# A change to a kernel

A Trainium2 kernel in raw Bass. Each change is traced through the code before it is run; then its result is given, and at the end why.

## The inputs

From the reference program:

~~~python
kernel_name = 'mk_seq_preln_d1_jaxref_r8_2db59b'
_drawn_inputs = setup_inputs
def setup_inputs(seed: int=0):
    np.random.seed(seed)
    _w = jnp.asarray
    def _L0_attn_setup():
        import jax, jax.numpy as jnp
        import numpy as np
        EMBED_DIM = 128
        key = jax.random.key(seed)
        ks = jax.random.split(key, 9)
        B, S, D = (4, 512, EMBED_DIM)
        s = 1.0 / np.sqrt(D)
        inp = {'x': jax.random.normal(ks[0], (B, S, D), dtype=jnp.float32)}
        names = ['q', 'k', 'v', 'out']
        for i, n in enumerate(names):
            inp[f'w_{n}'] = jax.random.uniform(ks[1 + 2 * i], (D, D), jnp.float32, -s, s)
            inp[f'b_{n}'] = jax.random.uniform(ks[2 + 2 * i], (D,), jnp.float32, -s, s)
        return inp
    _L0_attn_in = _L0_attn_setup()
    def _L0_ffn_setup():
        import jax, jax.numpy as jnp
        import numpy as np
        B, S, H, I, E = (2, 512, 128, 64, 8)
        key = jax.random.key(seed)
        ks = jax.random.split(key, 5)
        scale_h = 1.0 / np.sqrt(H)
        scale_i = 1.0 / np.sqrt(I)
        return {'hidden_states': jax.random.normal(ks[0], (B, S, H), dtype=jnp.float32), 'gate_w': jax.random.normal(ks[1], (E, H), dtype=jnp.float32) * scale_h, 'w_gate': jax.random.normal(ks[2], (E, I, H), dtype=jnp.float32) * scale_h, 'w_up': jax.random.normal(ks[3], (E, I, H), dtype=jnp.float32) * scale_h, 'w_down': jax.random.normal(ks[4], (E, H, I), dtype=jnp.float32) * scale_i}
    _L0_ffn_in = _L0_ffn_setup()
    _d = {'L0_attn_x': _L0_attn_in['x'], 'L0_attn_w_q': _L0_attn_in['w_q'], 'L0_attn_b_q': _L0_attn_in['b_q'], 'L0_attn_w_k': _L0_attn_in['w_k'], 'L0_attn_b_k': _L0_attn_in['b_k'], 'L0_attn_w_v': _L0_attn_in['w_v'], 'L0_attn_b_v': _L0_attn_in['b_v'], 'L0_attn_w_out': _L0_attn_in['w_out'], 'L0_attn_b_out': _L0_attn_in['b_out'], 'L0_ffn_gate_w': _L0_ffn_in['gate_w'], 'L0_ffn_w_gate': _L0_ffn_in['w_gate'], 'L0_ffn_w_up': _L0_ffn_in['w_up'], 'L0_ffn_w_down': _L0_ffn_in['w_down']}
    _x0 = _d['L0_attn_x']
    _d['L0_attn_x'] = jax.random.normal(jax.random.fold_in(jax.random.key(seed), 1), (8, 256, 128), dtype=_x0.dtype)
    del _x0
    return _d
def setup_inputs(seed=0):
    import zlib
    import numpy as np
    out = dict(_drawn_inputs(seed))
    spreads = {}
    factors = {'L0_attn_b_q': 4.869, 'L0_attn_b_k': 8.0}
    for name, (base, spread) in spreads.items():
        noise = np.random.default_rng([zlib.crc32(name.encode()), seed]).standard_normal(out[name].shape)
        drawn = base * np.exp(spread * noise) if base else spread * noise
        out[name] = jnp.asarray(drawn.astype(out[name].dtype))
    for name, factor in factors.items():
        out[name] = (out[name] * factor).astype(out[name].dtype)
    return out
~~~

## The kernel

This version passes the check below.

~~~python
from contextlib import ExitStack
import concourse.bass as bass
from concourse import mybir
F32 = mybir.dt.float32
F32R = mybir.dt.float32r
BF16 = mybir.dt.bfloat16
ALU = mybir.AluOpType
ACT = mybir.ActivationFunctionType
AX_X = mybir.AxisListType.X
P = 128
D = 128
BATCHES, SEQ = 8, 256
EXPERTS, HIDDEN = 8, 64
BT = SEQ // P
TILES = BATCHES * BT
CHUNKS = EXPERTS * HIDDEN // P
PER_CHUNK = P // HIDDEN
SCALE = float(D) ** -0.5
EPS = 1e-5
PENALTY = -1e30
LOOPED = 3
AHEAD = 2 * BT
PAIRS = (BATCHES - LOOPED) // 2
WQ, WK, WV, WOT, BQ, BK, BV = 0, D, 2 * D, 3 * D, 4 * D, 4 * D + 1, 4 * D + 2
ATTN_COLS = 4 * D + 3
def layer_kernel(nc, x, attn_w, bo, gate_up_t, down_t, router_t, out):
    with ExitStack() as ctx:
        def sb(name, shape, dt=F32):
            return ctx.enter_context(nc.sbuf_tensor(name, shape, dt))
        def bank(name):
            return ctx.enter_context(nc.psum_tensor(name, [P, 512], F32))
        def sem(name):
            return ctx.enter_context(nc.semaphore(name))
        x_all = sb("x_all", [P, TILES, D])
        x_bias = sb("x_bias", [P, TILES, D])
        x_mid = sb("x_mid", [P, TILES, D])
        y_all = sb("y_all", [P, TILES, D])
        attn_sb = sb("attn_sb", [P, ATTN_COLS])
        bo_row = sb("bo_row", [1, D])
        gate_up = sb("gate_up", [P, 2, CHUNKS, P])
        gate_up_hi = sb("gate_up_hi", [P, 2, CHUNKS, P], F32R)
        gate_up_lo = sb("gate_up_lo", [P, 2, CHUNKS, P], F32R)
        down_w = sb("down_w", [P, CHUNKS, D])
        router_w = sb("router_w", [P, EXPERTS])
        ident = sb("ident", [P, P])
        ones = sb("ones", [P, P])
        bv_wide = sb("bv_wide", [P, P])
        bq_wide = sb("bq_wide", [P, P])
        prefer = sb("prefer", [P, BT, EXPERTS])
        penalty = sb("penalty", [EXPERTS, CHUNKS, PER_CHUNK, HIDDEN], BF16)
        scratch = sb("scratch", [1, 1])
        eps = sb("eps", [P, TILES])
        half_neg = sb("half_neg", [P, TILES])
        m_sb = sb("m_sb", [P, D])
        q_bias = sb("q_bias", [P, 1])
        vo_sb = sb("vo_sb", [P, D + 1])
        out_bias = sb("out_bias", [P, D])
        qk_bias = sb("qk_bias", [P, 1])
        stats1 = sb("stats1", [P, TILES, 6])
        mv1 = sb("mv1", [P, TILES, 2])
        rstd1 = sb("rstd1", [P, TILES])
        shift1 = sb("shift1", [P, TILES])
        xn = sb("xn", [P, 2, BT, D])
        xn_t = sb("xn_t", [P, 2, SEQ])
        q_t = sb("q_t", [P, 2, SEQ])
        vo = sb("vo", [P, 2, BT, D + 1])
        shift = sb("shift", [P, 2, BT])
        neg_max = sb("neg_max", [P, 2, BT])
        neg_max_less = sb("neg_max_less", [P, 2, BT])
        exp_bias = sb("exp_bias", [P, 2, BT])
        probs = sb("probs", [P, 2, BT, SEQ])
        row_sum = sb("row_sum", [P, 2, BT])
        row_inv = sb("row_inv", [P, 2, BT])
        probs_t = sb("probs_t", [P, 2, BT, SEQ])
        stats2 = sb("stats2", [P, 2, BT, 6])
        mv2 = sb("mv2", [P, 2, BT, 2])
        var2 = sb("var2", [P, 2, BT])
        rstd2 = sb("rstd2", [P, 2, BT])
        centred = sb("centred", [P, 2, BT, D])
        xm = sb("xm", [P, 2, BT, D])
        xm_t = sb("xm_t", [P, 2, SEQ])
        top = sb("top", [P, 2, BT])
        is_top = sb("is_top", [P, 2, BT, EXPERTS])
        ranked = sb("ranked", [P, 2, BT, EXPERTS])
        first = sb("first", [P, 2, BT])
        unrouted = sb("unrouted", [P, 2, BT, EXPERTS])
        exp_top = sb("exp_top", [P, 2, BT])
        exp_top1 = sb("exp_top1", [P, 2, BT])
        route_w = sb("route_w", [P, 2, BT])
        xs = sb("xs", [P, 2, BT, D])
        xs_hi = sb("xs_hi", [P, 2, SEQ], F32R)
        xs_lo = sb("xs_lo", [P, 2, SEQ], F32R)
        unrouted_t = sb("unrouted_t", [EXPERTS, 2, SEQ], BF16)
        hid_t = sb("hid_t", [P, 2, CHUNKS, SEQ])
        tanh_g = sb("tanh_g", [P, 2, SEQ])
        silu2 = sb("silu2", [P, 2, SEQ])
        turn_bank = bank("turn_bank")
        query_bank = bank("query_bank")
        score_bank = bank("score_bank")
        probs_bank = bank("probs_bank")
        attn_bank = bank("attn_bank")
        even_bank, odd_bank = bank("gate_up_even"), bank("gate_up_odd")
        down_bank = bank("down_bank")
        loop_banks = (even_bank, odd_bank, attn_bank, even_bank)
        wide_banks = (even_bank, odd_bank, score_bank, probs_bank)
        x_first_in, x_rest_in = sem("x_first_in"), sem("x_rest_in")
        attn_in, bo_in, gate_up_in, down_in, router_in = (
            sem("attn_in"), sem("bo_in"), sem("gate_up_in"), sem("down_in"), sem("router_in"))
        out_stored = sem("out_stored")
        filled, wide_set = sem("filled"), sem("wide_set")
        ident_set, penalty_set, prefer_set = sem("ident_set"), sem("penalty_set"), sem("prefer_set")
        m_multiplied, vo_w_multiplied, bias_multiplied = (
            sem("m_multiplied"), sem("vo_w_multiplied"), sem("bias_multiplied"))
        m_ready, vo_w_ready, bias_ready = sem("m_ready"), sem("vo_w_ready"), sem("bias_ready")
        split_hi, split_ready = sem("split_hi"), sem("split_ready")
        stats1_done, mv1_done, var1_done, rstd1_done, shift1_done = (
            sem("stats1_done"), sem("mv1_done"), sem("var1_done"), sem("rstd1_done"), sem("shift1_done"))
        xn_done, xn_turned, xn_t_ready = sem("xn_done"), sem("xn_turned"), sem("xn_t_ready")
        q_multiplied, q_ready = sem("q_multiplied"), sem("q_ready")
        vo_multiplied, vo_ready = sem("vo_multiplied"), sem("vo_ready")
        scored, max_done, less_done, bias_done, exp_done = (
            sem("scored"), sem("max_done"), sem("less_done"), sem("bias_done"), sem("exp_done"))
        shift_done, row_inv_done, x_bias_ready = sem("shift_done"), sem("row_inv_done"), sem("x_bias_ready")
        probs_turned, probs_t_ready = sem("probs_turned"), sem("probs_t_ready")
        attended, x_mid_done = sem("attended"), sem("x_mid_done")
        stats2_done, mv2_done, var2_done, rstd2_done, xm_done = (
            sem("stats2_done"), sem("mv2_done"), sem("var2_done"), sem("rstd2_done"), sem("xm_done"))
        centred_done = sem("centred_done")
        xm_turned, xm_t_ready = sem("xm_turned"), sem("xm_t_ready")
        logits_done, top_done, top_exp_done = sem("logits_done"), sem("top_done"), sem("top_exp_done")
        is_top_done, ranked_done, first_done, unrouted_done = (
            sem("is_top_done"), sem("ranked_done"), sem("first_done"), sem("unrouted_done"))
        exp_top1_done, route_w_done = sem("exp_top1_done"), sem("route_w_done")
        unrouted_turned, unrouted_t_ready = sem("unrouted_turned"), sem("unrouted_t_ready")
        xs_done, xs_turned, xs_hi_ready, xs_lo_ready = (
            sem("xs_done"), sem("xs_turned"), sem("xs_hi_ready"), sem("xs_lo_ready"))
        gate_up_done, tanh_done, silu_done, hid_done = (
            sem("gate_up_done"), sem("tanh_done"), sem("silu_done"), sem("hid_done"))
        down_done, y_done = sem("down_done"), sem("y_done")
        x_dram = x.rearrange("b (h p) d -> p (b h) d", p=P)
        out_dram = out.rearrange("b (h p) d -> p (b h) d", p=P)
        def batch_tiles(buffer, b):
            return buffer[:, bass.ds(b * BT, BT), :]
        def tile_of(buffer, b, t):
            return buffer[:, bass.ds(b * BT + t, 1), :].rearrange("p a d -> p (a d)")
        def cols(t, width=P):
            return slice(t * width, (t + 1) * width)
        block = ctx.enter_context(nc.Block())
        @block.sync
        def _(sp):
            sp.dma_start(x_all[:, 0:AHEAD, :], x_dram[:, 0:AHEAD, :]).then_inc(x_first_in, 16)
            sp.dma_start(x_all[:, AHEAD:TILES, :], x_dram[:, AHEAD:TILES, :]).then_inc(x_rest_in, 16)
            sp.dma_start(down_w[:, :, :], down_t.rearrange("(c p) d -> p c d", p=P)).then_inc(down_in, 16)
            with sp.Fori(0, BATCHES) as h:
                sp.wait_ge(y_done, h + 1)
                sp.dma_start(batch_tiles(out_dram, h), batch_tiles(y_all, h)).then_inc(out_stored, 16)
            sp.wait_ge(out_stored, 16 * BATCHES)
        @block.gpsimd
        def _(pool):
            nc.gpsimd.memset(ident[:, :], 0.0).then_inc(ident_set, 1)
            pool.wait_ge(ident_set, 1)
            nc.gpsimd.affine_select(out=ident[:, :], in_=ident[:, :], compare_op=ALU.not_equal, fill=1.0,
                                    base=0, pattern=[[-1, P]], channel_multiplier=1).then_inc(ident_set, 1)
            def inverse_std1(lo, hi, step):
                pool.wait_ge(mv1_done, hi)
                nc.gpsimd.tensor_tensor(rstd1[:, lo:hi], mv1[:, lo:hi, 1], eps[:, lo:hi], ALU.add
                                        ).then_inc(var1_done, 1)
                pool.wait_ge(var1_done, step)
                nc.gpsimd.tensor_tensor(rstd1[:, lo:hi], rstd1[:, lo:hi], half_neg[:, lo:hi], ALU.pow
                                        ).then_inc(rstd1_done, 1)
            def inverse_std2(j, p):
                pool.wait_ge(mv2_done, j + 1)
                nc.gpsimd.tensor_tensor(var2[:, p, :], mv2[:, p, :, 1], eps[:, 0:BT], ALU.add
                                        ).then_inc(var2_done, 1)
                pool.wait_ge(var2_done, j + 1)
                nc.gpsimd.tensor_tensor(rstd2[:, p, :], var2[:, p, :], half_neg[:, 0:BT], ALU.pow
                                        ).then_inc(rstd2_done, 1)
            def normalise2(j, p):
                def spread(v):
                    return v.rearrange("p (t a) -> p t a", a=1).broadcast_to([P, BT, D])
                nc.gpsimd.tensor_tensor(centred[:, p, :, :], batch_tiles(x_mid, j), spread(mv2[:, p, :, 0]),
                                        ALU.subtract).then_inc(centred_done, 1)
                pool.wait_ge(centred_done, j + 1)
                nc.gpsimd.tensor_tensor(xm[:, p, :, :], centred[:, p, :, :], spread(rstd2[:, p, :]),
                                        ALU.mult).then_inc(xm_done, 1)
            def add_bias(i):
                bias = out_bias[:, :].rearrange("p (a d) -> p a d", a=1).broadcast_to([P, BT, D])
                nc.gpsimd.tensor_tensor(batch_tiles(x_bias, i), batch_tiles(x_all, i), bias, ALU.add
                                        ).then_inc(x_bias_ready, 1)
            pool.wait_ge(filled, 3)
            inverse_std1(0, AHEAD, 1)
            nc.gpsimd.memset(penalty[:, :, :, :], 0.0).then_inc(penalty_set, 1)
            pool.wait_ge(penalty_set, 1)
            nc.gpsimd.affine_select(out=penalty[:, :, :, :], in_=penalty[:, :, :, :], compare_op=ALU.not_equal,
                                    fill=PENALTY, base=0,
                                    pattern=[[-PER_CHUNK, CHUNKS], [-1, PER_CHUNK], [0, HIDDEN]],
                                    channel_multiplier=1).then_inc(penalty_set, 1)
            nc.gpsimd.iota(prefer[:, :, :], pattern=[[0, BT], [-1, EXPERTS]], base=EXPERTS,
                           channel_multiplier=0, allow_small_or_imprecise_dtypes=True).then_inc(prefer_set, 1)
            inverse_std1(AHEAD, LOOPED * BT, 2)
            inverse_std1(LOOPED * BT, TILES, 3)
            pool.wait_ge(x_rest_in, 16)
            pool.wait_ge(bias_ready, 1)
            for b in range(LOOPED):
                add_bias(b)
            pool.wait_ge(split_hi, 1)
            nc.gpsimd.tensor_tensor(gate_up_lo[:, :, :, :], gate_up[:, :, :, :],
                                    gate_up_hi[:, :, :, :].bitcast(F32), ALU.subtract).then_inc(split_ready, 1)
            for b in range(LOOPED):
                inverse_std2(b, b % 2)
                normalise2(b, b % 2)
            with pool.Fori(0, PAIRS) as pair:
                for p in range(2):
                    add_bias(pair * 2 + (LOOPED + p))
                    inverse_std2(pair * 2 + (LOOPED + p), 1 - p)
                    normalise2(pair * 2 + (LOOPED + p), 1 - p)
            add_bias(BATCHES - 1)
            inverse_std2(BATCHES - 1, 1)
            normalise2(BATCHES - 1, 1)
        @block.scalar
        def _(act):
            act.dma_start(attn_sb[:, :], attn_w).then_inc(attn_in, 16)
            act.dma_start(bo_row[:, :], bo).then_inc(bo_in, 16)
            act.dma_start(gate_up[:, :, :, :], gate_up_t.rearrange("d (a c p) -> d a c p", a=2, p=P)
                          ).then_inc(gate_up_in, 16)
            act.dma_start(router_w[:, :], router_t).then_inc(router_in, 16)
            nc.scalar.preload_act_table(ACT.Exp)
            def keep_vo_product():
                product = odd_bank
                act.wait_ge(vo_w_multiplied, 1)
                nc.scalar.activation(vo_sb[:, 0:D], product[:, 0:D], ACT.Copy)
                nc.scalar.activation(vo_sb[:, D:D + 1], product[:, D:D + 1], ACT.Copy, scale=SCALE
                                     ).then_inc(vo_w_ready, 1)
            def keep_biases():
                products = even_bank
                act.wait_ge(bias_multiplied, 1)
                nc.scalar.activation(qk_bias[:, :], products[:, D:D + 1], ACT.Copy, scale=SCALE)
                nc.scalar.activation(out_bias[:, :], products[:, 0:D], ACT.Copy).then_inc(bias_ready, 1)
            def normalise1(i, p):
                for t in range(BT):
                    tile = bass.ds(i * BT + t, 1)
                    last = nc.scalar.activation(xn[:, p, t, :], tile_of(x_all, i, t), ACT.Identity,
                                                scale=rstd1[:, tile], bias=shift1[:, tile])
                last.then_inc(xn_done, 1)
            def keep_xn(i, p, source=turn_bank):
                act.wait_ge(xn_turned, i + 1)
                nc.scalar.activation(xn_t[:, p, :], source[:, 0:SEQ], ACT.Copy).then_inc(xn_t_ready, 1)
            def keep_q(i, p, source=query_bank):
                act.wait_ge(q_multiplied, i + 1)
                nc.scalar.activation(q_t[:, p, :], source[:, 0:SEQ], ACT.Identity, scale=SCALE,
                                     bias=q_bias[:, 0:1]).then_inc(q_ready, 1)
            def keep_vo(i, p, source=probs_bank):
                act.wait_ge(vo_multiplied, i + 1)
                nc.scalar.activation(vo[:, p, :, :],
                                     source[:, 0:BT * (D + 1)].rearrange("p (t n) -> p t n", t=BT),
                                     ACT.Copy).then_inc(vo_ready, 1)
            def exponents(i, p, source=score_bank, tiles=range(BT)):
                act.wait_ge(bias_done, i + 1)
                for t in tiles:
                    last = nc.scalar.activation(probs[:, p, t, :], source[:, cols(t, SEQ)], ACT.Exp,
                                                bias=exp_bias[:, p, t:t + 1], accum_out=row_sum[:, p, t:t + 1])
                if t == BT - 1:
                    last.then_inc(exp_done, 1)
            def keep_probs(i, p, source=probs_bank):
                act.wait_ge(probs_turned, i + 1)
                nc.scalar.activation(probs_t[:, p, :, :], source[:, :].rearrange("p (j i) -> p j i", j=BT),
                                     ACT.Copy).then_inc(probs_t_ready, 1)
            def keep_xm(j, p):
                act.wait_ge(xm_turned, j + 1)
                nc.scalar.activation(xm_t[:, p, :], turn_bank[:, 0:SEQ], ACT.Copy).then_inc(xm_t_ready, 1)
            def exp_of_top(j, p):
                act.wait_ge(top_done, j + 1)
                nc.scalar.activation(exp_top[:, p, :], top[:, p, :], ACT.Exp, scale=-1.0).then_inc(top_exp_done, 1)
            def weigh_xm(j, p):
                act.wait_ge(route_w_done, j + 1)
                for t in range(BT):
                    last = nc.scalar.activation(xs[:, p, t, :], xm[:, p, t, :], ACT.Copy,
                                                scale=route_w[:, p, t:t + 1])
                last.then_inc(xs_done, 1)
            def keep_unrouted(j, p):
                act.wait_ge(unrouted_turned, j + 1)
                nc.scalar.activation(unrouted_t[:, p, :], query_bank[0:EXPERTS, 0:SEQ], ACT.Copy
                                     ).then_inc(unrouted_t_ready, 1)
            def round_xs(j, p):
                act.wait_ge(xs_turned, j + 1)
                nc.scalar.activation(xs_hi[:, p, :], turn_bank[:, 0:SEQ], ACT.Copy).then_inc(xs_hi_ready, 1)
            def tanh_of_gate(h, c, banks=loop_banks):
                act.wait_ge(gate_up_done, CHUNKS * h + c + 1)
                if c >= 2 or banks is wide_banks:
                    act.wait_ge(silu_done, CHUNKS * h + c - 1)
                nc.scalar.activation(tanh_g[:, c % 2, :], banks[c][:, 0:SEQ], ACT.Tanh, scale=0.5
                                     ).then_inc(tanh_done, 1)
            def round_weights():
                act.wait_ge(gate_up_in, 16)
                nc.scalar.activation(gate_up_hi[:, :, :, :], gate_up[:, :, :, :], ACT.Copy).then_inc(split_hi, 1)
            keep_vo_product()
            keep_xn(0, 0)
            keep_xn(1, 1, attn_bank)
            keep_q(0, 0)
            keep_vo(0, 0)
            keep_q(1, 1, turn_bank)
            keep_biases()
            keep_vo(1, 1, attn_bank)
            act.wait_ge(shift1_done, 1)
            act.wait_ge(xn_done, 2)
            normalise1(2, 0)
            exponents(0, 0)
            keep_xn(2, 0, even_bank)
            keep_probs(0, 0)
            keep_q(2, 0, odd_bank)
            exponents(1, 1, down_bank)
            keep_probs(1, 1, query_bank)
            keep_vo(2, 0, turn_bank)
            round_weights()
            exponents(2, 0, even_bank)
            keep_xm(0, 0)
            keep_probs(2, 0, odd_bank)
            exp_of_top(0, 0)
            act.wait_ge(shift1_done, 2)
            normalise1(3, 1)
            weigh_xm(0, 0)
            keep_unrouted(0, 0)
            round_xs(0, 0)
            def one_pass(i, j, h, a, p):
                keep_xn(i, a, query_bank)
                keep_xm(j, a)
                tanh_of_gate(h, 0)
                keep_q(i, a)
                exp_of_top(j, a)
                keep_vo(i, a)
                tanh_of_gate(h, 1)
                exponents(i, a, tiles=[0])
                tanh_of_gate(h, 2)
                exponents(i, a, tiles=[1])
                tanh_of_gate(h, 3)
                weigh_xm(j, a)
                keep_probs(i, a)
                keep_unrouted(j, a)
                round_xs(j, a)
            with act.Fori(0, PAIRS) as pair:
                for p in range(2):
                    one_pass(pair * 2 + (LOOPED + p), pair * 2 + (LOOPED + p - 2), pair * 2 + (LOOPED + p - 3),
                             1 - p, p)
                    normalise1(pair * 2 + (LOOPED + p + 1), p)
            one_pass(7, 5, 4, 1, 0)
            tanh_of_gate(5, 0, wide_banks)
            for j, h in ((6, 5), (7, 6)):
                keep_xm(j, j % 2)
                tanh_of_gate(h, 1, wide_banks)
                exp_of_top(j, j % 2)
                tanh_of_gate(h, 2, wide_banks)
                weigh_xm(j, j % 2)
                keep_unrouted(j, j % 2)
                tanh_of_gate(h, 3, wide_banks)
                round_xs(j, j % 2)
                tanh_of_gate(h + 1, 0, wide_banks)
            for c in range(1, CHUNKS):
                tanh_of_gate(7, c, wide_banks)
        @block.vector
        def _(dve):
            nc.vector.memset(eps[:, :], EPS).then_inc(filled, 1)
            nc.vector.memset(half_neg[:, :], -0.5).then_inc(filled, 1)
            nc.vector.memset(ones[:, :], 1.0).then_inc(filled, 1)
            def statistics1(lo, hi):
                for t in range(lo, hi):
                    nc.vector.bn_stats(stats1[:, t, :], x_all[:, t, :]).then_inc(stats1_done, 1)
                for t in range(lo, hi):
                    dve.wait_ge(stats1_done, t + 1)
                    nc.vector.bn_aggr(mv1[:, t, :], stats1[:, t, :]).then_inc(mv1_done, 1)
            def mean_shift(lo, hi, step):
                dve.wait_ge(rstd1_done, step + 1)
                nc.vector.scalar_tensor_tensor(out=shift1[:, lo:hi], in0=mv1[:, lo:hi, 0], scalar=-1.0,
                                               in1=rstd1[:, lo:hi], op0=ALU.mult, op1=ALU.mult
                                               ).then_inc(shift1_done, 1)
            def row_shift(i, p):
                dve.wait_ge(vo_ready, i + 1)
                nc.vector.tensor_scalar(shift[:, p, :], vo[:, p, :, D], qk_bias[:, 0:1], None, ALU.add
                                        ).then_inc(shift_done, 1)
            def row_maxima(i, p, source=score_bank):
                dve.wait_ge(scored, i + 1)
                nc.vector.tensor_reduce(neg_max[:, p, :], source[:, :].rearrange("p (t j) -> p t j", t=BT),
                                        AX_X, ALU.max, negate=True).then_inc(max_done, 1)
            def less_shift(i, p):
                dve.wait_ge(shift_done, i + 1)
                dve.wait_ge(max_done, i + 1)
                nc.vector.tensor_tensor(neg_max_less[:, p, :], neg_max[:, p, :], shift[:, p, :], ALU.subtract
                                        ).then_inc(less_done, 1)
            def exponent_bias(i, p):
                dve.wait_ge(less_done, i + 1)
                nc.vector.tensor_tensor(exp_bias[:, p, :], neg_max_less[:, p, :], shift[:, p, :], ALU.add
                                        ).then_inc(bias_done, 1)
            def row_inverse(i, p):
                dve.wait_ge(exp_done, i + 1)
                nc.vector.reciprocal(row_inv[:, p, :], row_sum[:, p, :]).then_inc(row_inv_done, 1)
            def add_attention(i, p, source=attn_bank):
                dve.wait_ge(x_bias_ready, i + 1)
                dve.wait_ge(row_inv_done, i + 1)
                dve.wait_ge(attended, i + 1)
                for t in range(BT):
                    last = nc.vector.scalar_tensor_tensor(
                        out=tile_of(x_mid, i, t), in0=source[:, cols(t)], scalar=row_inv[:, p, t:t + 1],
                        in1=tile_of(x_bias, i, t), op0=ALU.mult, op1=ALU.add)
                last.then_inc(x_mid_done, 1)
            def carry_wait():
                nc.vector.memset(scratch[:, :], 0.0)
            def statistics2(j, p):
                dve.wait_ge(x_mid_done, j + 1)
                carry_wait()
                for t in range(BT):
                    last = nc.vector.bn_stats(stats2[:, p, t, :], tile_of(x_mid, j, t))
                last.then_inc(stats2_done, 1)
            def moments2(j, p):
                dve.wait_ge(stats2_done, j + 1)
                carry_wait()
                for t in range(BT):
                    last = nc.vector.bn_aggr(mv2[:, p, t, :], stats2[:, p, t, :])
                last.then_inc(mv2_done, 1)
            def normalise1(i, p):
                for t in range(BT):
                    last = nc.vector.tensor_scalar(xn[:, p, t, :], x_all[:, i * BT + t, :],
                                                   mv1[:, i * BT + t, 0:1], rstd1[:, i * BT + t:i * BT + t + 1],
                                                   ALU.subtract, ALU.mult)
                last.then_inc(xn_done, 1)
            def choose_expert(j, p, source=query_bank):
                logits = source[:, 0:BT * EXPERTS].rearrange("p (t e) -> p t e", t=BT)
                def spread(v):
                    return v[:, p, :].rearrange("p (t a) -> p t a", a=1).broadcast_to([P, BT, EXPERTS])
                dve.wait_ge(logits_done, j + 1)
                nc.vector.tensor_reduce(top[:, p, :], logits, AX_X, ALU.max).then_inc(top_done, 1)
                dve.wait_ge(top_done, j + 1)
                nc.vector.tensor_tensor(is_top[:, p, :, :], logits, spread(top), ALU.is_equal
                                        ).then_inc(is_top_done, 1)
                dve.wait_ge(is_top_done, j + 1)
                nc.vector.tensor_tensor(ranked[:, p, :, :], is_top[:, p, :, :], prefer[:, :, :], ALU.mult
                                        ).then_inc(ranked_done, 1)
                dve.wait_ge(ranked_done, j + 1)
                nc.vector.tensor_reduce(first[:, p, :], ranked[:, p, :, :], AX_X, ALU.max).then_inc(first_done, 1)
                dve.wait_ge(first_done, j + 1)
                nc.vector.tensor_tensor(unrouted[:, p, :, :], ranked[:, p, :, :], spread(first), ALU.not_equal
                                        ).then_inc(unrouted_done, 1)
            def one_and_exp_of_top(j, p):
                dve.wait_ge(top_exp_done, j + 1)
                nc.vector.tensor_scalar(exp_top1[:, p, :], exp_top[:, p, :], 1.0, None, ALU.add
                                        ).then_inc(exp_top1_done, 1)
            def weight_of_expert(j, p):
                dve.wait_ge(exp_top1_done, j + 1)
                nc.vector.reciprocal(route_w[:, p, :], exp_top1[:, p, :]).then_inc(route_w_done, 1)
            def rest_of_xs(j, p):
                dve.wait_ge(xs_hi_ready, j + 1)
                nc.vector.tensor_tensor(xs_lo[:, p, :], turn_bank[:, 0:SEQ], xs_hi[:, p, :].bitcast(F32),
                                        ALU.subtract).then_inc(xs_lo_ready, 1)
            def hidden(h, p, c, banks=loop_banks):
                gate_up_bank = banks[c]
                dve.wait_ge(tanh_done, CHUNKS * h + c + 1)
                nc.vector.scalar_tensor_tensor(out=silu2[:, c % 2, :], in0=tanh_g[:, c % 2, :], scalar=1.0,
                                               in1=gate_up_bank[:, 0:SEQ], op0=ALU.add, op1=ALU.mult
                                               ).then_inc(silu_done, 1)
                dve.wait_ge(silu_done, CHUNKS * h + c + 1)
                nc.vector.scalar_tensor_tensor(out=hid_t[:, p, c, :], in0=gate_up_bank[:, SEQ:2 * SEQ], scalar=0.5,
                                               in1=silu2[:, c % 2, :], op0=ALU.mult, op1=ALU.mult
                                               ).then_inc(hid_done, 1)
            def add_experts(h):
                dve.wait_ge(down_done, h + 1)
                nc.vector.tensor_tensor(batch_tiles(y_all, h),
                                        down_bank[:, 0:BT * D].rearrange("p (t d) -> p t d", t=BT),
                                        batch_tiles(x_mid, h), ALU.add).then_inc(y_done, 1)
            def keep_m():
                dve.wait_ge(m_multiplied, 1)
                nc.vector.tensor_copy(m_sb[:, :], even_bank[:, 0:D]).then_inc(m_ready, 1)
                nc.vector.tensor_scalar(q_bias[:, :], even_bank[:, D:D + 1], SCALE, None, ALU.mult
                                        ).then_inc(m_ready, 1)
            dve.wait_ge(x_first_in, 16)
            statistics1(0, AHEAD)
            dve.wait_ge(attn_in, 16)
            nc.vector.tensor_copy(bv_wide[:, :], attn_sb[:, BV:BV + 1].broadcast_to([P, P])).then_inc(wide_set, 1)
            nc.vector.tensor_copy(bq_wide[:, :], attn_sb[:, BQ:BQ + 1].broadcast_to([P, P])).then_inc(wide_set, 1)
            keep_m()
            dve.wait_ge(rstd1_done, 1)
            normalise1(0, 0)
            normalise1(1, 1)
            dve.wait_ge(x_rest_in, 16)
            statistics1(AHEAD, LOOPED * BT)
            statistics1(LOOPED * BT, LOOPED * BT + 4)
            mean_shift(AHEAD, LOOPED * BT, 1)
            statistics1(LOOPED * BT + 4, TILES)
            dve.wait_ge(bias_ready, 1)
            row_maxima(0, 0)
            row_shift(0, 0)
            less_shift(0, 0)
            exponent_bias(0, 0)
            row_maxima(1, 1, down_bank)
            row_shift(1, 1)
            less_shift(1, 1)
            exponent_bias(1, 1)
            mean_shift(LOOPED * BT, TILES, 2)
            row_inverse(0, 0)
            add_attention(0, 0)
            statistics2(0, 0)
            moments2(0, 0)
            row_inverse(1, 1)
            row_maxima(2, 0, even_bank)
            row_shift(2, 0)
            less_shift(2, 0)
            exponent_bias(2, 0)
            add_attention(1, 1, score_bank)
            statistics2(1, 1)
            moments2(1, 1)
            dve.wait_ge(prefer_set, 1)
            choose_expert(0, 0)
            one_and_exp_of_top(0, 0)
            weight_of_expert(0, 0)
            row_inverse(2, 0)
            add_attention(2, 0, down_bank)
            rest_of_xs(0, 0)
            statistics2(2, 0)
            moments2(2, 0)
            def one_pass(i, j, h, a, p):
                hidden(h, p, 0)
                choose_expert(j, a, attn_bank)
                row_maxima(i, a)
                row_shift(i, a)
                one_and_exp_of_top(j, a)
                less_shift(i, a)
                weight_of_expert(j, a)
                exponent_bias(i, a)
                hidden(h, p, 1)
                hidden(h, p, 2)
                hidden(h, p, 3)
                row_inverse(i, a)
                rest_of_xs(j, a)
            with dve.Fori(0, PAIRS) as pair:
                for p in range(2):
                    i, j, h = pair * 2 + (LOOPED + p), pair * 2 + (LOOPED + p - 2), pair * 2 + (LOOPED + p - 3)
                    one_pass(i, j, h, 1 - p, p)
                    add_attention(i, 1 - p)
                    add_experts(h)
                    statistics2(i, 1 - p)
                    moments2(i, 1 - p)
            one_pass(7, 5, 4, 1, 0)
            add_attention(7, 1)
            add_experts(4)
            hidden(5, 1, 0, wide_banks)
            statistics2(7, 1)
            moments2(7, 1)
            for j, h in ((6, 5), (7, 6)):
                choose_expert(j, j % 2)
                one_and_exp_of_top(j, j % 2)
                weight_of_expert(j, j % 2)
                hidden(h, h % 2, 1, wide_banks)
                hidden(h, h % 2, 2, wide_banks)
                rest_of_xs(j, j % 2)
                hidden(h, h % 2, 3, wide_banks)
                hidden(h + 1, 1 - h % 2, 0, wide_banks)
                add_experts(h)
            for c in range(1, CHUNKS):
                hidden(7, 1, c, wide_banks)
            add_experts(7)
        @block.tensor
        def _(pe):
            wq, wk, wv, wo_t = (attn_sb[:, w:w + D] for w in (WQ, WK, WV, WOT))
            def m_product():
                pe.wait_ge(attn_in, 16)
                nc.tensor.matmul(even_bank[:, 0:D], wq, wk, start=True, stop=True)
                nc.tensor.matmul(even_bank[:, D:D + 1], wk, attn_sb[:, BQ:BQ + 1], start=True, stop=True
                                 ).then_inc(m_multiplied, 1)
            def vo_product():
                nc.tensor.matmul(odd_bank[:, 0:D], wv, wo_t, start=True, stop=True)
                nc.tensor.matmul(odd_bank[:, D:D + 1], wq, attn_sb[:, BK:BK + 1], start=True, stop=True
                                 ).then_inc(vo_w_multiplied, 1)
            def bias_products():
                biases = even_bank
                pe.wait_ge(m_ready, 2)
                pe.wait_ge(wide_set, 2)
                nc.tensor.matmul(biases[:, D:D + 1], bq_wide[:, :], attn_sb[:, BK:BK + 1], start=True, stop=True)
                pe.wait_ge(filled, 3)
                pe.wait_ge(bo_in, 16)
                nc.tensor.matmul(biases[:, 0:D], bv_wide[:, :], wo_t, start=True, stop=False)
                nc.tensor.matmul(biases[:, 0:D], ones[0:1, :], bo_row[:, :], start=False, stop=True
                                 ).then_inc(bias_multiplied, 1)
            def turn(source, p, done, target=turn_bank):
                for t in range(BT):
                    last = nc.tensor.transpose(target[:, cols(t)], source[:, p, t, :], ident[:, :])
                last.then_inc(done, 1)
            def turn_xn(i, p, target=turn_bank):
                pe.wait_ge(xn_done, i + 1)
                turn(xn, p, xn_turned, target)
            def query(i, p, target=query_bank):
                pe.wait_ge(xn_t_ready, i + 1)
                nc.tensor.matmul(target[:, 0:SEQ], m_sb[:, :], xn_t[:, p, :], start=True, stop=True
                                 ).then_inc(q_multiplied, 1)
            def value(i, p, target=probs_bank):
                pe.wait_ge(xn_t_ready, i + 1)
                for t in range(BT):
                    last = nc.tensor.matmul(target[:, cols(t, D + 1)], xn_t[:, p, cols(t)], vo_sb[:, :],
                                            start=True, stop=True)
                last.then_inc(vo_multiplied, 1)
            def scores(i, p, target=score_bank):
                pe.wait_ge(q_ready, i + 1)
                for t in range(BT):
                    last = nc.tensor.matmul(target[:, cols(t, SEQ)], q_t[:, p, cols(t)], xn_t[:, p, :],
                                            start=True, stop=True)
                last.then_inc(scored, 1)
            def turn_probs(i, p, target=probs_bank):
                pe.wait_ge(vo_ready, i + 1)
                pe.wait_ge(exp_done, i + 1)
                for j in range(BT):
                    for t in range(BT):
                        last = nc.tensor.transpose(target[:, j * SEQ + t * P:j * SEQ + (t + 1) * P],
                                                   probs[:, p, t, cols(j)], ident[:, :])
                last.then_inc(probs_turned, 1)
            def attend(i, p, target=attn_bank):
                pe.wait_ge(probs_t_ready, i + 1)
                for t in range(BT):
                    for j in range(BT):
                        last = nc.tensor.matmul(target[:, cols(t)], probs_t[:, p, j, cols(t)],
                                                vo[:, p, j, 0:D], start=(j == 0), stop=(j == BT - 1))
                last.then_inc(attended, 1)
            def turn_xm(j, p):
                pe.wait_ge(xm_done, j + 1)
                turn(xm, p, xm_turned)
            def logits(j, p, target=query_bank):
                pe.wait_ge(xm_t_ready, j + 1)
                for t in range(BT):
                    last = nc.tensor.matmul(target[:, cols(t, EXPERTS)], xm_t[:, p, cols(t)],
                                            router_w[:, :], start=True, stop=True)
                last.then_inc(logits_done, 1)
            def turn_unrouted(j, p):
                pe.wait_ge(unrouted_done, j + 1)
                for t in range(BT):
                    last = nc.tensor.transpose(query_bank[0:EXPERTS, cols(t)], unrouted[:, p, t, :], ident[:, :])
                last.then_inc(unrouted_turned, 1)
            def turn_xs(j, p):
                pe.wait_ge(xs_done, j + 1)
                turn(xs, p, xs_turned)
            def gate_and_up(h, p, c, banks=loop_banks):
                target = banks[c]
                if c == 0:
                    pe.wait_ge(xs_lo_ready, h + 1)
                    pe.wait_ge(unrouted_t_ready, h + 1)
                if banks is wide_banks:
                    pe.wait_ge(hid_done, max(CHUNKS * 5, CHUNKS * h + c + 1 - CHUNKS))
                elif banks[c] in banks[:c]:
                    pe.wait_ge(hid_done, CHUNKS * h + banks.index(banks[c]) + 1)
                for which in range(2):
                    half = target[:, cols(which, SEQ)]
                    w_hi, w_lo = gate_up_hi[:, which, c, :], gate_up_lo[:, which, c, :]
                    if which == 0:
                        nc.tensor.matmul(half, penalty[:, c, :, :].rearrange("e s i -> e (s i)"),
                                         unrouted_t[:, p, :], start=True, stop=False)
                    nc.tensor.matmul(half, w_lo, xs_hi[:, p, :], start=(which == 1), stop=False)
                    nc.tensor.matmul(half, w_hi, xs_lo[:, p, :], start=False, stop=False)
                    last = nc.tensor.matmul(half, w_hi, xs_hi[:, p, :], start=False, stop=True)
                last.then_inc(gate_up_done, 1)
            def down(h, p, t, chunks):
                pe.wait_ge(hid_done, CHUNKS * h + chunks[-1] + 1)
                for c in chunks:
                    last = nc.tensor.matmul(down_bank[:, cols(t)], hid_t[:, p, c, cols(t)], down_w[:, c, :],
                                            start=(c == 0), stop=(c == CHUNKS - 1))
                if t == BT - 1 and c == CHUNKS - 1:
                    last.then_inc(down_done, 1)
            every = list(range(CHUNKS))
            m_product()
            vo_product()
            pe.wait_ge(ident_set, 2)
            turn_xn(0, 0)
            turn_xn(1, 1, attn_bank)
            query(0, 0)
            pe.wait_ge(vo_w_ready, 1)
            value(0, 0)
            query(1, 1, turn_bank)
            scores(0, 0)
            bias_products()
            value(1, 1, attn_bank)
            scores(1, 1, down_bank)
            pe.wait_ge(bias_ready, 1)
            turn_xn(2, 0, even_bank)
            turn_probs(0, 0)
            query(2, 0, odd_bank)
            value(2, 0, turn_bank)
            attend(0, 0)
            scores(2, 0, even_bank)
            turn_probs(1, 1, query_bank)
            attend(1, 1, score_bank)
            turn_xm(0, 0)
            turn_probs(2, 0, odd_bank)
            pe.wait_ge(router_in, 16)
            logits(0, 0)
            attend(2, 0, down_bank)
            turn_unrouted(0, 0)
            turn_xs(0, 0)
            pe.wait_ge(split_ready, 1)
            pe.wait_ge(penalty_set, 2)
            pe.wait_ge(down_in, 16)
            def one_pass(i, j, h, a, p):
                pe.wait_ge(unrouted_t_ready, h + 1)
                turn_xn(i, a, query_bank)
                pe.wait_ge(xs_lo_ready, h + 1)
                turn_xm(j, a)
                gate_and_up(h, p, 0)
                query(i, a)
                pe.wait_ge(x_mid_done, i)
                logits(j, a, attn_bank)
                value(i, a)
                scores(i, a)
                gate_and_up(h, p, 1)
                pe.wait_ge(is_top_done, j + 1)
                gate_and_up(h, p, 2)
                gate_and_up(h, p, 3)
                turn_unrouted(j, a)
                down(h, p, 0, [0, 1])
                turn_probs(i, a)
                down(h, p, 0, [2])
                turn_xs(j, a)
                down(h, p, 0, [3])
                attend(i, a)
                down(h, p, 1, every)
            with pe.Fori(0, PAIRS) as pair:
                for p in range(2):
                    one_pass(pair * 2 + (LOOPED + p), pair * 2 + (LOOPED + p - 2), pair * 2 + (LOOPED + p - 3),
                             1 - p, p)
            one_pass(7, 5, 4, 1, 0)
            gate_and_up(5, 1, 0, wide_banks)
            for j, h in ((6, 5), (7, 6)):
                turn_xm(j, j % 2)
                gate_and_up(h, h % 2, 1, wide_banks)
                logits(j, j % 2)
                gate_and_up(h, h % 2, 2, wide_banks)
                gate_and_up(h, h % 2, 3, wide_banks)
                turn_unrouted(j, j % 2)
                turn_xs(j, j % 2)
                down(h, h % 2, 0, every[:-1])
                gate_and_up(h + 1, 1 - h % 2, 0, wide_banks)
                down(h, h % 2, 0, every[-1:])
                down(h, h % 2, 1, every)
            for c in every[1:]:
                gate_and_up(7, 1, c, wide_banks)
            pe.wait_ge(y_done, 7)
            down(7, 1, 0, every[:-1])
            down(7, 1, 0, every[-1:])
            down(7, 1, 1, every)
def kernel(**inputs):
    import numpy as np
    import concourse.bacc as bacc
    from concourse.bass_utils import run_bass_kernel_spmd
    def f32(name):
        return np.asarray(inputs[name])
    def column(name):
        return f32(name).reshape(D, 1)
    arrays = {
        "x": f32("L0_attn_x"),
        "attn_w": np.concatenate([f32("L0_attn_w_q"), f32("L0_attn_w_k"), f32("L0_attn_w_v"), f32("L0_attn_w_out").T,
                                  column("L0_attn_b_q"), column("L0_attn_b_k"), column("L0_attn_b_v")], axis=1),
        "bo": f32("L0_attn_b_out").reshape(1, D),
        "gate_up_t": np.concatenate([f32("L0_ffn_w_gate").reshape(EXPERTS * HIDDEN, D).T,
                                     f32("L0_ffn_w_up").reshape(EXPERTS * HIDDEN, D).T], axis=1),
        "down_t": f32("L0_ffn_w_down").transpose(0, 2, 1).reshape(EXPERTS * HIDDEN, D),
        "router_t": f32("L0_ffn_gate_w").T,
    }
    nc = bacc.Bacc("TRN2", target_bir_lowering=False, num_devices=1)
    sent, args = {}, []
    for name, a in arrays.items():
        a = np.ascontiguousarray(a)
        sent[f"in_{name}"] = a
        args.append(nc.dram_tensor(f"in_{name}", a.shape, mybir.dt.from_np(a.dtype), kind="ExternalInput").ap())
    out = nc.dram_tensor("out_x", [BATCHES, SEQ, D], F32, kind="ExternalOutput").ap()
    layer_kernel(nc, *args, out)
    result = run_bass_kernel_spmd(nc, [sent], core_ids=[0])
    return result.results[0]["out_x"]
~~~

## The check

Each version is built for the chip and then run in the instruction-level simulator with its race detector on. The run must end, and the outputs must be finite and agree with the reference within bounds. A version can fail by a data race, a semaphore race, a deadlock, NaN or inf, wrong values, a read of memory that it has not written, or a refusal by the build. The simulator fills memory that was never written with NaN and refuses most reads of bytes that still belong to an earlier tile. The race detector takes semaphore waits and drains, with what follows from them, as order. Queue order serves between TensorE's matmuls and transposes, except in the row-tile case below; on another engine it does not order a compute instruction's write after an earlier compute instruction's read, whatever the distance. It also counts as data races, when nothing orders them, two engines on one PSUM bank and 32-partition quadrant, reads included; two matmuls from different row tiles of one tiling mode into one bank and quadrant; and two Pool instructions in which different Q7 cores both read or both write the same 16 partitions, the cores being counted from each operand's start partition. A wait on an engine's compute instruction covers its earlier compute instructions. Most reads of SBUF or PSUM bytes last written under another tensor's name are refused, padding included.

## Change 1, to the kernel above

~~~diff
--- before.py
+++ after.py
@@ -200,12 +200,12 @@
             inverse_std1(AHEAD, LOOPED * BT, 2)
             inverse_std1(LOOPED * BT, TILES, 3)
             pool.wait_ge(x_rest_in, 16)
+            pool.wait_ge(split_hi, 1)
+            nc.gpsimd.tensor_tensor(gate_up_lo[:, :, :, :], gate_up[:, :, :, :],
+                                    gate_up_hi[:, :, :, :].bitcast(F32), ALU.subtract).then_inc(split_ready, 1)
             pool.wait_ge(bias_ready, 1)
             for b in range(LOOPED):
                 add_bias(b)
-            pool.wait_ge(split_hi, 1)
-            nc.gpsimd.tensor_tensor(gate_up_lo[:, :, :, :], gate_up[:, :, :, :],
-                                    gate_up_hi[:, :, :, :].bitcast(F32), ALU.subtract).then_inc(split_ready, 1)
             for b in range(LOOPED):
                 inverse_std2(b, b % 2)
                 normalise2(b, b % 2)
@@ -298,25 +298,23 @@
             keep_xn(1, 1, attn_bank)
             keep_q(0, 0)
             keep_vo(0, 0)
+            round_weights()
+            keep_biases()
             keep_q(1, 1, turn_bank)
-            keep_biases()
+            exponents(0, 0)
             keep_vo(1, 1, attn_bank)
-            act.wait_ge(shift1_done, 1)
-            act.wait_ge(xn_done, 2)
-            normalise1(2, 0)
-            exponents(0, 0)
             keep_xn(2, 0, even_bank)
             keep_probs(0, 0)
             keep_q(2, 0, odd_bank)
             exponents(1, 1, down_bank)
             keep_probs(1, 1, query_bank)
             keep_vo(2, 0, turn_bank)
-            round_weights()
             exponents(2, 0, even_bank)
             keep_xm(0, 0)
             keep_probs(2, 0, odd_bank)
             exp_of_top(0, 0)
-            act.wait_ge(shift1_done, 2)
+            act.wait_ge(shift1_done, 1)
+            act.wait_ge(xn_done, 3)
             normalise1(3, 1)
             weigh_xm(0, 0)
             keep_unrouted(0, 0)
@@ -367,8 +365,8 @@
                 for t in range(lo, hi):
                     dve.wait_ge(stats1_done, t + 1)
                     nc.vector.bn_aggr(mv1[:, t, :], stats1[:, t, :]).then_inc(mv1_done, 1)
-            def mean_shift(lo, hi, step):
-                dve.wait_ge(rstd1_done, step + 1)
+            def mean_shift(lo, hi):
+                dve.wait_ge(rstd1_done, 3)
                 nc.vector.scalar_tensor_tensor(out=shift1[:, lo:hi], in0=mv1[:, lo:hi, 0], scalar=-1.0,
                                                in1=rstd1[:, lo:hi], op0=ALU.mult, op1=ALU.mult
                                                ).then_inc(shift1_done, 1)
@@ -481,18 +479,19 @@
             dve.wait_ge(x_rest_in, 16)
             statistics1(AHEAD, LOOPED * BT)
             statistics1(LOOPED * BT, LOOPED * BT + 4)
-            mean_shift(AHEAD, LOOPED * BT, 1)
             statistics1(LOOPED * BT + 4, TILES)
+            row_maxima(0, 0)
             dve.wait_ge(bias_ready, 1)
-            row_maxima(0, 0)
             row_shift(0, 0)
             less_shift(0, 0)
             exponent_bias(0, 0)
+            dve.wait_ge(rstd1_done, 2)
+            normalise1(2, 0)
             row_maxima(1, 1, down_bank)
             row_shift(1, 1)
             less_shift(1, 1)
             exponent_bias(1, 1)
-            mean_shift(LOOPED * BT, TILES, 2)
+            mean_shift(LOOPED * BT, TILES)
             row_inverse(0, 0)
             add_attention(0, 0)
             statistics2(0, 0)
@@ -667,9 +666,9 @@
             query(0, 0)
             pe.wait_ge(vo_w_ready, 1)
             value(0, 0)
-            query(1, 1, turn_bank)
             scores(0, 0)
             bias_products()
+            query(1, 1, turn_bank)
             value(1, 1, attn_bank)
             scores(1, 1, down_bank)
             pe.wait_ge(bias_ready, 1)
@@ -681,6 +680,7 @@
             scores(2, 0, even_bank)
             turn_probs(1, 1, query_bank)
             attend(1, 1, score_bank)
+            pe.wait_ge(vo_ready, 3)
             turn_xm(0, 0)
             turn_probs(2, 0, odd_bank)
             pe.wait_ge(router_in, 16)
~~~

### Trace

1. Hunks in order.
- Pool: `gate_up_lo` subtraction and its `split_hi` wait move ahead of `bias_ready` and `add_bias`.
- Scalar: `round_weights()` moves up after `keep_vo(0, 0)`. `keep_biases` precedes `keep_q(1, 1, turn_bank)`, and `exponents(0, 0)` precedes `keep_vo(1, 1, attn_bank)`. `normalise1(2, 0)` goes with its waits, and `normalise1(3, 1)` waits `shift1_done` 1 and `xn_done` 3.
- Vector: `mean_shift(lo, hi)` waits `rstd1_done` 3 and is called once, for tiles 6..15. `row_maxima(0, 0)` precedes the `bias_ready` wait, and `normalise1(2, 0)` is added.
- Tensor: `query(1, 1, turn_bank)` goes after `bias_products()`, and `pe.wait_ge(vo_ready, 3)` comes before `turn_xm(0, 0)`.

2. Does the early split close a wait cycle? Pool needs `split_hi`; Scalar reaches `round_weights` after `keep_vo(0, 0)`, which needs only `value(0, 0)`. That needs `xn_t_ready` 1 and `vo_w_ready` 1. The three `inverse_std1` calls precede the split, so `rstd1_done` 3 depends only on `mv1_done` 16, which Vector reaches before `row_maxima(0, 0)`. `gate_up` is covered by `act.wait_ge(gate_up_in, 16)` and then `split_hi`. No cycle here.

3. Scalar against Tensor order. `keep_biases` needs `bias_multiplied`; Tensor issues `bias_products` before `query(1)`, matching Scalar's order. `keep_q(1)` gives `q_ready` 2, then `scores(1)` runs. `exponents(0)` needs `bias_done` 1: Vector takes `scored` 1, `bias_ready` 1 and `vo_ready` 1, all earlier. `keep_vo(1)` then gives `vo_ready` 2 for `row_shift(1)`. `turn_xn(2)` needs `xn_done` 3, made by Vector before `row_maxima(1)`. `exponents(1)` needs `bias_done` 2, and nothing in that chain comes from later Scalar work.

4. Does the new Vector `normalise1(2, 0)` overwrite xn slot 0 while `turn_xn(0, 0)` reads it? Vector's `dve.wait_ge(scored, i + 1)` at i=0 is met by `scores(0)`, later on Tensor than that transpose, so the read is covered. Its inputs: `rstd1_done` 2 follows Pool's wait for `mv1_done` 6, covering mv1 and rstd1 columns 4 and 5. `x_all` is covered by `x_rest_in`. The operand forms are those of batches 0 and 1, all fp32 SBUF with [P,1] scalars, which the Trainium skill's VectorE page allows.

5. Counts: Vector raises `xn_done` to 3. Scalar waits 3 before its own fourth increment, so no two engines' increments mix. `shift1_done` now reaches only 1, and its sole wait asks for 1. Columns 6..15 serve batches 3..7; the last in-loop normalise is 2+3+1+1 = 7. Columns 4 and 5 are no longer read. `x_all` reaches Scalar through Vector's `x_rest_in` wait and then `shift1_done`.
For xn slot 1, `normalise1(3, 1)` follows `keep_xn(1)`, which waited `xn_turned` 2. For slot 0, `normalise1(4, 0)` follows `keep_xn(2)` and `xn_done` 3.

6. PSUM banks.
- even_bank: `m_ready` 2 precedes the bias products, `bias_ready` 1 precedes `turn_xn(2)`, and `q_ready` 3 precedes `scores(2)`.
- turn_bank: `query(1)` follows `xn_t_ready` 2; `value(2)` follows `q_ready` 2, taken in `scores(1)`.
- attn_bank: `value(1)` follows `xn_t_ready` 2; `attend(0)` waits `probs_t_ready` 1, and `keep_probs(0)` still follows `keep_vo(1)`.
- score_bank: Vector's maxima precede `bias_done` 1, hence `exponents(0)`; `attend(1)` comes after `exp_done` 1.
- odd_bank: `keep_q(2)` is covered by `q_ready` 3 before `turn_probs(2)`.
- down_bank: `probs_t_ready` 3 covers `exponents(1)`, itself after the maxima.

7. What did the late `round_weights` cover? It followed `keep_vo(2, 0, turn_bank)`, so Pool's `xm_done` used to imply that read of turn_bank was over. With the split early, `xm_done` 1 no longer implies it, and `turn_xm(0, 0)` would write the bank against Scalar's read. `pe.wait_ge(vo_ready, 3)` restores precisely that edge. Can it hang? `keep_vo(2)` needs `value(2)` and `keep_probs(1)`, whose `turn_probs(1)` is earlier on Tensor. It is met.

8. Other reuse near that block. `keep_vo(2)` overwrites vo slot 0, which `attend(0)` reads; Scalar's `keep_probs(1)` waited `probs_turned` 2, after that attend on Tensor. Pool's `normalise2(2, 0)` rewrites xm slot 0; it needs `mv2_done` 3, and Vector's `moments2(2)` follows `rest_of_xs(0)`, hence `xs_hi_ready` 1, after `weigh_xm(0)`. `logits(0)` into query_bank waits `xm_t_ready` 1, past `keep_probs(1)`. `exponents(2)` overwrites row_sum slot 0 only after `bias_done` 3, which follows `row_inverse(0)`.

9. Values: batch 2 becomes (x − mean)·rstd instead of x·rstd + shift, the same quantity to rounding. `out_bias` and `qk_bias` are still read after `bias_ready`.

10. No fault found. The riskiest access is `turn_xm(0, 0)` writing turn_bank after `keep_vo(2)` reads it, closed by `pe.wait_ge(vo_ready, 3)`; next is Vector's xn slot 0 write, closed by `scored` 1. The forecast is a pass.

Verdict before the run: it passes the check (chance of passing: 92 in 100).

### Result

The version passed the check.

## Why change 1 passed

A near version failed with a data race:

~~~text
PsumBankConflict: PSUM bank conflict (core 0): PE WRITE(turn_bank) and the earlier Activation READ(turn_bank) both use PSUM bank 0, partitions 0-31, and nothing orders them: the earlier instruction is Activation instruction #24 and engine PE is only synchronized with Activation instructions through #23.
Prior Instruction I-238 : ACT Activation wait:S[vo_multiplied]>=3 out=[dt.float32@vo_set:[[516, 128], [1, 258]]] in=[dt.float32@turn_bank_set:[[512, 128], [1, 258]], 0, 1, 0] func=ActivationFunctionType.Copy  update:S[vo_ready]++1
[cut]
~~~

From that version to this one:

~~~diff
--- before.py
+++ after.py
@@ -681,4 +681,5 @@
             turn_probs(1, 1, query_bank)
             attend(1, 1, score_bank)
+            pe.wait_ge(vo_ready, 3)
             turn_xm(0, 0)
             turn_probs(2, 0, odd_bank)
~~~

The riskiest point is bank reuse at `turn_xm(0, 0)`: it transposes into `turn_bank`, which Scalar's `keep_vo(2, 0, turn_bank)` reads.

In the kernel before the change, `round_weights()` followed that read. Pool's `pool.wait_ge(split_hi, 1)` preceded `normalise2(0, 0)`, so Tensor's wait for `xm_done` 1 also covered the read. Change 1 moves `round_weights()` ahead of `keep_biases()`, and `xm_done` 1 then no longer implies the read is over. The added `pe.wait_ge(vo_ready, 3)` orders it directly: the third `vo_ready` increment belongs to that activation.

The near version lacks only this line. Its message names Activation instruction #24, a read of `turn_bank` waiting on `vo_multiplied` 3 and raising `vo_ready`, which is `keep_vo(2)`. Tensor was synchronized only through #23, which fits `keep_probs(1, 1, query_bank)`, taken by `attend(1, 1, score_bank)` through `probs_t_ready` 2. The message does not print the PE instruction; it is likely `turn_xm(0, 0)`.

The deciding rule is in the message and in the Trainium skill's PSUM page: two engines on one bank and quadrant must be ordered. The wait cannot hang, since `value(2, 0, turn_bank)` and `turn_probs(1, 1, query_bank)` are earlier on Tensor. A chip run is not run.

The trace in hindsight. The forecast was right, and step 7 decided it: it named the lost edge through `split_hi` and `xm_done`, and the wait that replaces it.

Step 2 is false in "`rstd1_done` 3 depends only on `mv1_done` 16". Pool also waits for `ident_set` 1, `filled` 3, `penalty_set` 1 and `var1_done` 3 on the way; each is met by Vector's opening memsets or by Pool's own earlier instructions, so the absence of a cycle stands.

The other steps' counts agree with the code: `xn_done` 3, one `shift1_done` increment, last in-loop normalise 7. The pass settles, for the simulator only, the hang question in step 7 and the slot reuse in steps 4, 5 and 8. No step rested on left-out lines.

To carry over. When a block with a semaphore increment is moved earlier on its engine, list which earlier reads its increment used to cover for other engines, and check that each later PSUM write into those banks still has a wait that reaches the read.
